# A change to a kernel

A Trainium2 kernel in raw Bass. Each change is traced through the code before it is run; then its result is given, and at the end why.

## The inputs

The reference program's inputs, by name, type and shape:

~~~text
x: float32 [12500, 128]
src: int32 [212500]
dst: int32 [212500]
edge_attr_64: float32 [212500, 64]
edge_weight: float32 [212500]
node_vec: float32 [12500]
L0_gnn_time_w: float32 [32]
L0_gnn_time_b: float32 [32]
L0_gnn_Wq: float32 [128, 128]
L0_gnn_bq: float32 [128]
L0_gnn_Wk: float32 [128, 128]
L0_gnn_bk: float32 [128]
L0_gnn_Wv: float32 [128, 128]
L0_gnn_bv: float32 [128]
L0_gnn_We: float32 [96, 128]
L0_gnn_Wskip: float32 [128, 128]
L0_gnn_bskip: float32 [128]
L1_gnn_gcn_w: float32 [2, 128, 128]
L1_gnn_gcn_b: float32 [2, 128]
L1_gnn_nb_w: float32 [2, 128, 128]
L1_gnn_nb_b: float32 [2, 128]
L1_gnn_self_w: float32 [2, 128, 128]
L1_gnn_self_b: float32 [2, 128]
L1_gnn_att_w: float32 [2, 256, 1]
L1_gnn_att_b: float32 [2, 1]
~~~

## The kernel

This version passes the check below. Parts that the changes do not touch are left out, as marked.

~~~python
from contextlib import ExitStack
import concourse.bass as bass
from concourse import mybir
F32 = mybir.dt.float32
BF16 = mybir.dt.bfloat16
I32 = mybir.dt.int32
U32 = mybir.dt.uint32
ALU = mybir.AluOpType
ACT = mybir.ActivationFunctionType
AX = mybir.AxisListType
P = 128
N, D = 12500, 128
E = 212500
HEADS, CH = 2, 64
MSG, TDIM = 64, 32
LAYERS = 2
NB = -(-N // P)
FULL = N // P
REST = N - FULL * P
EP, EC = 125, E // 125
STREAMS = 5
STEPS = EC // STREAMS
BINS = STREAMS * NB
MAX_TILES = -(-((E + NB * (P - 1)) // P) // 16) * 16
QUADS = MAX_TILES // 4
GROUP = 8
TBL = MAX_TILES + 16
NEG = -1e30
KV = 2 * D + 1
LR = D + 1
R0 = 4 + MSG
R0E = R0 + TDIM
R1 = 2
HW = CH + 1
SB = 7
# ... lines 36 to 43 left out
def is_loop(q):
    return not isinstance(q, int)
def run_steps(eng, peel, total, body):
    for q in range(peel):
        body(q, q % 4)
    fours = (total - peel) // 4
    with eng.Fori(0, fours) as i:
        for r in range(4):
            body(4 * i + (peel + r), (peel + r) % 4)
    for q in range(peel + 4 * fours, total):
        body(q, q % 4)
# ... lines 55 to 59 left out
def wait_used(eng, sem, value):
    if is_loop(value) or value > 0:
        eng.wait_ge(sem, value)
class Chain:
    def __init__(self, eng, sem, base):
        self.eng, self.sem, self.base, self.n = eng, sem, base, 0
    def then(self, instruction):
        instruction.then_inc(self.sem, 1)
        self.n += 1
        self.eng.wait_ge(self.sem, self.base + self.n)
def semaphores(nc, stack, prefix):
    taken = []
    def take(name):
        taken.append(nc.alloc_semaphore(prefix + name))
        return taken[-1]
# ... lines 75 to 80 left out
def build(nc, a, out):
    top = ExitStack()
    with top:
# ... lines 84 to 88 left out
        rec1 = dram("rec1", [MAX_TILES * P, R1], F32)
        btab = [dram("bucket_of_tile0", [TBL], I32), dram("bucket_of_tile1", [TBL], I32)]
        def sb(name, shape, dt, stack=top):
            return stack.enter_context(nc.sbuf_tensor(name, shape, dt))
        c = dict(
            iota=sb("iota", [P, P], F32), icol=sb("icol", [P, 1], F32), ident=sb("ident", [P, P], F32),
# ... lines 95 to 97 left out
        acc = sb("acc", [P, NB, HEADS * HW], F32)
# ... lines 99 to 102 left out
        for key in range(2):
# ... lines 104 to 107 left out
        with ExitStack() as st:
# ... lines 109 to 111 left out
            for l in range(LAYERS):
                with ExitStack() as s2:
                    convolution(nc, s2, c, l, regA, acc, ltab[l], rec1, btab[1])
                with ExitStack() as s2:
                    last = l == LAYERS - 1
# ... lines 117 to 121 left out
        sem = semaphores(nc, st, "i_")
# ... lines 123 to 134 left out
            nc.vector.tensor_copy(c["iota"][:], ii[:])
            nc.vector.tensor_copy(c["icol"][:], ic[:]).then_inc(cast_ready, 1)
            dve.wait_ge(cast_ready, 1)
            nc.vector.tensor_scalar(c["ident"][:], c["iota"][:], c["icol"][:, 0:1], None, ALU.is_equal)
# ... lines 139 to 143 left out
def node_tables(nc, st, a, c, xall, q_all, kvtab, rec0, rec1, acc):
    def sb(name, shape, dt=F32):
        return st.enter_context(nc.sbuf_tensor("n_" + name, shape, dt))
    sem = semaphores(nc, st, "n_")
    w = sb("w", [P, 3, D])
    bias = sb("bias", [P, 3, D])
# ... lines 150 to 155 left out
    psT = st.enter_context(nc.psum_tensor("n_psT", [P, 1024], F32))
    ps = [st.enter_context(nc.psum_tensor(f"n_ps{k}", [P, 1024], F32)) for k in range(3)]
# ... lines 158 to 186 left out
    def _(act):
# ... lines 188 to 191 left out
        for k in range(4):
            act.dma_start(r0[:, k * half:(k + 1) * half, :],
                          fill0[:].rearrange("p t d -> p (t d)").unsqueeze(1).broadcast_to([P, half, GROUP * R0])).then_inc(stored0, 16)
        act.wait_ge(loaded, 64)
        def turn(i):
            wait_used(act, turned, i)
            nc.scalar.copy(xs[:], xall[:, bass.ds(i * SB, SB), :]).then_inc(xs_ready, 1)
            wait_used(act, kv_stored, 16 * i)
            nc.scalar.copy(kv[:, :, 2 * D:KV], nv[:, bass.ds(i * SB, SB), :]).then_inc(nv_ready, 1)
# ... lines 201 to 209 left out
                m = nc.tensor.transpose(psT[:, j * D:(j + 1) * D], xs[:, j, :], c["ident"][:])
# ... lines 211 to 220 left out
    def _(dve):
        dve.wait_ge(small, 96)
        nc.vector.tensor_scalar(bias[:, 0, :], bias[:, 0, :], CH ** -0.5, None, ALU.mult).then_inc(bias_ready, 1)
        dve.wait_ge(bias_ready, 1)
        def turn(i):
            dve.wait_ge(turned, i + 1)
            wait_used(dve, products, i)
            nc.vector.tensor_copy(xT[:].rearrange("p b d -> p (b d)"), psT[:, 0:SB * D]).then_inc(xT_ready, 1)
# ... lines 229 to 233 left out
            nc.vector.scalar_tensor_tensor(q_all[:, bass.ds(i * SB, SB), :], view(0), CH ** -0.5, bb(0),
                                           ALU.mult, ALU.add).then_inc(q_ready, 1)
# ... lines 236 to 238 left out
            nc.vector.tensor_tensor(kv[:, :, D:2 * D], view(2), bb(2), ALU.add).then_inc(kv_ready, 1)
        turns(dve, 1, NSTEP, turn)
def bin_edges(nc, st, a, c, key, rec, btab):
    pre = f"b{key}_"
    def sb(name, shape, dt=F32):
        return st.enter_context(nc.sbuf_tensor(pre + name, shape, dt))
    sem = semaphores(nc, st, pre)
# ... lines 246 to 252 left out
    before = sb("before", [EP, EP], BF16)
    rest = sb("rest", [EP, EP], BF16)
    ones_b = sb("ones_b", [EP, EP], BF16)
    hot = [sb(f"hot{k}", [EP, STREAMS, NB], BF16) for k in range(2)]
# ... lines 257 to 268 left out
    pos = sb("pos", [EP, 4, STREAMS], I32)
    slot = [sb(f"slot{k}", [EP, STREAMS], I32) for k in range(4)]
# ... lines 271 to 276 left out
    hot_ready, hot_used, prep_done = sem("hot_ready"), sem("hot_used"), sem("prep_done")
    start_ready, table_ready, table_stored = sem("start_ready"), sem("table_ready"), sem("table_stored")
    hot2_ready, rank_ready, rank_read = sem("hot2_ready"), sem("rank_ready"), sem("rank_read")
    turn_begun = sem("turn_begun")
    pos_step, slot_ready, payload_ready = sem("pos_step"), sem("slot_ready"), sem("payload_ready")
    message_in = [sem(f"message_in{k}") for k in range(4)]
    scattered = [sem(f"scattered{k}") for k in range(4)]
# ... lines 284 to 288 left out
    def _(sp):
# ... lines 290 to 292 left out
        if key == 0:
            sp.dma_start(times[:], a["edge_weight"].rearrange("(p c) -> p c", p=EP)).then_inc(edges_in, 16)
            msgs = a["edge_attr_64"].rearrange("(p c) d -> p c d", p=EP)
            def turn(i):
                for u in range(4):
                    wait_used(sp, scattered[u], 16 * STREAMS * i)
                    sp.dma_start(recs[u][:, :, 4:R0], msgs[:, bass.ds((4 * i + u) * STREAMS, STREAMS), :]).then_inc(message_in[u], 16)
# ... lines 300 to 304 left out
    def _(pool):
        nc.gpsimd.iota(tid_i[:], [[1, tcols]], base=0, channel_multiplier=tcols).then_inc(tid_ready, 1)
# ... lines 307 to 311 left out
        with pool.Fori(0, quarter) as i:
            for u in range(4):
                pool.wait_ge(slot_ready, 4 * i + (u + 1))
# ... lines 315 to 317 left out
                pool.sem_inc(turn_begun, 1)
                for j in range(STREAMS):
                    nc.gpsimd.indirect_dma_start(
                        out=rec, out_offset=bass.IndirectOffsetOnAxis(slot[u][:, j:j + 1].bitcast(U32), 0),
                        in_=recs[u][:, j, :], in_offset=None).then_inc(scattered[u], 16)
        for u in range(4):
            pool.wait_ge(scattered[u], 16 * STREAMS * quarter)
    @block.scalar
    def _(act):
        act.wait_ge(edges_in, 48 if key == 0 else 32)
        act.wait_ge(prep_done, 1)
        def turn(i):
            for u in range(4):
                wait_used(act, scattered[u], 16 * STREAMS * i)
# ... lines 332 to 343 left out
    def _(pe):
        pe.wait_ge(prep_done, 1)
        nc.tensor.matmul(ps_cnt[0:EP, 0:BINS], ones_b[:], hot[1][:].rearrange("p s b -> p (s b)"), start=True, stop=True).then_inc(hot_used, 1)
        with pe.Fori(0, quarter) as i:
            for u in range(4):
                pe.wait_ge(hot_ready, 4 * i + (u + 1))
# ... lines 350 to 361 left out
    def _(dve):
        dve.wait_ge(edges_in, 48 if key == 0 else 32)
# ... lines 364 to 368 left out
        nc.vector.tensor_copy(iota_b[:], c["iota"][0:EP, 0:NB])
        nc.vector.tensor_scalar(before[:], c["iota"][0:EP, 0:EP], c["icol"][0:EP, 0:1], None, ALU.is_gt)
        nc.vector.tensor_scalar(rest[:], c["iota"][0:EP, 0:EP], c["icol"][0:EP, 0:1], None, ALU.is_le)
        nc.vector.memset(ones_b[:], 1.0)
        ch.then(nc.vector.memset(hot[1][:], 0.0))
        dve.sem_inc(prep_done, 1)
# ... lines 375 to 378 left out
        def count(i):
            for u in range(4):
                wait_used(dve, hot_used, 4 * i + u)
                one_hot(u % 2, 4 * i + u).then_inc(hot_ready, 1)
# ... lines 383 to 396 left out
        dve.sem_inc(start_ready, 1)
        dve.wait_ge(tid_ready, 1)
        ch.then(nc.vector.tensor_copy(tid[:], tid_i[:]))
        ch.then(nc.vector.tensor_tensor(ended[:], bins[0:111, 2, :].unsqueeze(1).broadcast_to([111, tcols, NB]),
                                        tid[:].unsqueeze(2).broadcast_to([111, tcols, NB]), ALU.is_le))
        ch.then(nc.vector.tensor_reduce(bt[:], ended[:], AX.X, ALU.add))
        nc.vector.tensor_scalar(bt_i[:], bt[:], float(NB - 1), None, ALU.min).then_inc(table_ready, 1)
        def rank(i):
            for u in range(4):
                q = 4 * i + u
                one_hot(u % 2, q).then_inc(hot2_ready, 1)
                dve.wait_ge(hot2_ready, q + 1)
                dve.wait_ge(rank_ready, q + 1)
                nc.vector.tensor_tensor(hit[:].rearrange("p s b -> p (s b)"), hot[u % 2][:].rearrange("p s b -> p (s b)"),
                                        ps_pos[0:EP, 0:BINS], ALU.mult).then_inc(rank_read, 1)
                dve.wait_ge(rank_read, q + 1)
# ... lines 413 to 424 stand in the diff
    def sb(name, shape, dt=F32):
        return st.enter_context(nc.sbuf_tensor("a_" + name, shape, dt))
    sem = semaphores(nc, st, "a_")
    def ps(name, width=512):
        return st.enter_context(nc.psum_tensor("a_" + name, [P, width], F32))
    we = sb("we", [MSG + TDIM, D])
    tw = sb("tw", [P, TDIM])
    tb = sb("tb", [P, TDIM])
    brow = sb("brow", [1, TBL], I32)
    ball = sb("ball", [P, TBL], I32)
    pen = sb("pen", [P, TBL])
    rec = [sb(f"rec{k}", [P, GROUP, R0E]) for k in range(2)]
    g = [sb(f"g{k}", [P, 4, KV]) for k in range(4)]
    hot = [sb(f"hot{k}", [P, 4, P]) for k in range(4)]
    miss = [sb(f"miss{k}", [P, 4, P]) for k in range(4)]
    hotT = [sb(f"hotT{k}", [P, 4 * P]) for k in range(4)]
    eaT = [sb(f"eaT{k}", [MSG + TDIM, 4 * P]) for k in range(2)]
# ... lines 442 to 444 left out
    zz = sb("zz", [P, GROUP, TDIM])
    za = sb("za", [P, GROUP, TDIM])
    kk = sb("kk", [P, 4, D])
    qk = sb("qk", [P, 4, D])
    vv = [sb(f"vv{k}", [P, 4, D]) for k in range(2)]
    score = [sb(f"score{k}", [P, 4, HEADS]) for k in range(2)]
    sc = sb("sc", [P, 4, HEADS, P])
    tmax = sb("tmax", [P, 4, HEADS])
    mx = [sb(f"mx{k}", [P, 5, HEADS]) for k in range(2)]
    old = sb("old", [P, 4, HEADS])
    penq = [sb(f"penq{k}", [P, 4]) for k in range(4)]
    dd = [sb(f"dd{k}", [P, 2, 4, HEADS]) for k in range(2)]
    ex = [sb(f"ex{k}", [P, 2, 4, HEADS]) for k in range(2)]
    wv = [sb(f"wv{k}", [P, 4, HEADS, HW]) for k in range(2)]
    psET, psE, psHT, psQ = ps("psET"), ps("psE"), ps("psHT"), ps("psQ")
    psX, psA = ps("psX", 1024), ps("psA", 1024)
    small, table_in, pen_step, pen_ready, turn_begun = sem("small"), sem("table_in"), sem("pen_step"), sem("pen_ready"), sem("turn_begun")
    rec_in = [sem(f"rec_in{k}") for k in range(2)]
    gathered = [sem(f"gathered{k}") for k in range(4)]
    miss_ready, hot_ready, angle_ready, enc_ready = sem("miss_ready"), sem("hot_ready"), sem("angle_ready"), sem("enc_ready")
    ea_turned, eaT_ready, hot_turned, hotT_ready = sem("ea_turned"), sem("eaT_ready"), sem("hot_turned"), sem("hotT_ready")
    e_ready, qg_ready, vv_ready, qk_ready, sc_ready = sem("e_ready"), sem("qg_ready"), sem("vv_ready"), sem("qk_ready"), sem("sc_ready")
    sc_turned, tmax_ready, mx_ready, m_ready, dd_ready = sem("sc_turned"), sem("tmax_ready"), sem("mx_ready"), sem("m_ready"), sem("dd_ready")
    ex_ready, wv_ready, sum_ready, added, pen_in = sem("ex_ready"), sem("wv_ready"), sem("sum_ready"), sem("added"), sem("pen_in")
    enc_step, abs_ready, score_ready, mx_step = sem("enc_step"), sem("abs_ready"), sem("score_ready"), sem("mx_step")
    block = st.enter_context(nc.Block())
    PSM = 2 * HEADS * HW + 8
    def sums(i):
        at = 512 * (i // 2) + (i % 2) * HEADS * HW
        return psA[:, at:at + HEADS * HW]
    def front_of(q):
        return q // 2 + 1 if isinstance(q, int) else None
    groups = QUADS // 2
    TOTAL = QUADS + 2
    def fronts(q, r):
        if r % 2:
            return None
        if isinstance(q, int):
            f = q // 2 + 1
            return (f, f % 2) if f < groups else None
        return ("loop", (r // 2 + 1) % 2)
    def steps(eng, body, lead=None):
# ... lines 487 to 497 left out
    def live(q):
        return is_loop(q) or 0 <= q < QUADS
# ... lines 500 to 502 left out
    def _(sp):
        sp.dma_start(we[0:MSG, :], a["L0_gnn_We"][TDIM:TDIM + MSG, :]).then_inc(small, 16)
        sp.dma_start(we[MSG:MSG + TDIM, :], a["L0_gnn_We"][0:TDIM, :]).then_inc(small, 16)
        sp.dma_start(tw[:], a["L0_gnn_time_w"].rearrange("(o d) -> o d", o=1).broadcast_to([P, TDIM])).then_inc(small, 16)
        sp.dma_start(tb[:], a["L0_gnn_time_b"].rearrange("(o d) -> o d", o=1).broadcast_to([P, TDIM])).then_inc(small, 16)
        sp.dma_start(brow[:], btab.rearrange("(o d) -> o d", o=1)).then_inc(table_in, 16)
        sp.dma_start(ball[:], btab.rearrange("(o d) -> o d", o=1).broadcast_to([P, TBL])).then_inc(table_in, 16)
        r0 = rec0.rearrange("(g p t) d -> g p t d", p=P, t=GROUP)
        def load(f, s):
            sp.dma_start(rec[s][:, :, 0:R0], r0[bass.ds(f, 1), :, :, :].rearrange("o p t d -> (o p) t d")).then_inc(rec_in[s], 16)
        load(0, 0)
        load(1, 1)
# ... lines 515 to 521 stand in the diff
            reload(2 * i + 3, 1)
    @block.gpsimd
    def _(pool):
        def front(f, s, k, loop):
            pool.wait_ge(rec_in[s], 16 * k + 16)
            for h in range(2):
# ... lines 528 to 543 stand in the diff
            front(2 * i + 2, 0, i + 1, True)
            front(2 * i + 3, 1, i + 1, True)
    @block.scalar
    def _(act):
        def front(f, s, q, first):
            act.wait_ge(angle_ready, f + 1)
            nc.scalar.activation(za[:], zz[:], ACT.Abs).then_inc(abs_ready, 1)
            act.wait_ge(abs_ready, f + 1)
            nc.scalar.activation(rec[s][:, :, R0:R0E], za[:], ACT.Sin, bias=c["half_pi"][:, 0:1], scale=-1.0).then_inc(enc_ready, 1)
            for h in range(2):
                r = 2 * s + h
                act.wait_ge(ea_turned, 2 * f + (h + 1))
                if not first:
                    act.wait_ge(e_ready, 2 * f + (h - 1))
                nc.scalar.copy(eaT[h][:], psET[0:MSG + TDIM, :]).then_inc(eaT_ready, 1)
# ... lines 559 to 567 stand in the diff
                front(f, (r // 2 + 1) % 2, q, False)
            if live(q + 2):
                turned_hot(q + 2, (r + 2) % 4)
        front(0, 0, 0, True)
        turned_hot(0, 0)
        turned_hot(1, 1)
        steps(act, body)
    @block.tensor
    def _(pe):
        def front(f, s):
            for h in range(2):
                r = 2 * s + h
                if h == 0:
                    pe.wait_ge(enc_ready, f + 1)
                wait_used(pe, eaT_ready, 2 * f + h)
                for j in range(4):
                    m = nc.tensor.transpose(psET[0:MSG + TDIM, j * P:(j + 1) * P], rec[s][:, 4 * h + j, 4:R0E], c["ident"][:])
                m.then_inc(ea_turned, 1)
        def turn_hot(q, r):
            pe.wait_ge(hot_ready, q + 1)
            wait_used(pe, hotT_ready, q)
            for j in range(4):
                m = nc.tensor.transpose(psHT[:, j * P:(j + 1) * P], hot[r][:, j, :], c["ident"][:])
            m.then_inc(hot_turned, 1)
        def edge_and_query(q, r):
            pe.wait_ge(eaT_ready, q + 1)
            wait_used(pe, vv_ready, q)
            for j in range(4):
                m = nc.tensor.matmul(psE[:, j * D:(j + 1) * D], eaT[r % 2][:, j * P:(j + 1) * P], we[:], start=True, stop=True)
            m.then_inc(e_ready, 1)
            pe.wait_ge(hotT_ready, q + 1)
            wait_used(pe, qk_ready, q)
            _, bs = nc.values_load_multi_w_load_instructions(brow[0:1, bass.ds(4 * q, 4)], engines=[mybir.EngineType.PE],
                                                             min_val=0, max_val=NB - 1, skip_runtime_bounds_check_because="the table is clamped to the last bucket")
            for j in range(4):
                m = nc.tensor.matmul(psQ[:, j * D:(j + 1) * D], hotT[r][:, j * P:(j + 1) * P], q_all[:, bass.ds(bs[j], 1), :].rearrange("p o d -> p (o d)"),
# ... lines 604 to 616 stand in the diff
                for j in range(4):
                    m = nc.tensor.matmul(psA[:, PSM + 2 * j:PSM + 2 * j + 2], hotT[p][:, j * P:(j + 1) * P], mx[p % 2][:, j + 1, :], start=True, stop=True)
# ... lines 619 to 624 stand in the diff
                    m = nc.tensor.matmul(sums(j), hot[p][:, j, :], wv[p % 2][:, j, :, :].rearrange("p h w -> p (h w)"), start=True, stop=True)
                m.then_inc(sum_ready, 1)
            if f is not None:
                front(f, (r // 2 + 1) % 2)
            if live(q + 2):
                turn_hot(q + 2, (r + 2) % 4)
        pe.wait_ge(small, 64)
        pe.wait_ge(table_in, 32)
        front(0, 0)
# ... lines 634 to 638 left out
    def _(dve):
        def front(f, s, k, q):
            for h in range(2):
                r = 2 * s + h
                dve.wait_ge(gathered[r], 64 * k + 64)
                m = nc.vector.tensor_tensor(rel[:, 4 * h:4 * h + 4], g[r][:, :, 2 * D], rec[s][:, 4 * h:4 * h + 4, 0], ALU.subtract)
            cs = Chain(dve, enc_step, 6 * f)
            cs.then(m)
            tw_b = tw[:].unsqueeze(1).broadcast_to([P, GROUP, TDIM])
            cs.then(nc.vector.tensor_tensor(arg[:], rel[:].unsqueeze(2).broadcast_to([P, GROUP, TDIM]), tw_b, ALU.mult))
            cs.then(nc.vector.tensor_tensor(arg[:], arg[:], tb[:].unsqueeze(1).broadcast_to([P, GROUP, TDIM]), ALU.add))
            cs.then(nc.vector.tensor_scalar(cyc[:], arg[:], INV_TWO_PI, MAGIC, ALU.mult, ALU.add))
            cs.then(nc.vector.tensor_scalar(cyc[:], cyc[:], MAGIC, None, ALU.subtract))
            cs.then(nc.vector.scalar_tensor_tensor(arg[:], cyc[:], -TWO_PI_HI, arg[:], ALU.mult, ALU.add))
            wait_used(dve, enc_ready, f)
            nc.vector.scalar_tensor_tensor(zz[:], cyc[:], -TWO_PI_LO, arg[:], ALU.mult, ALU.add).then_inc(angle_ready, 1)
        def one_hot(q, r):
            if is_loop(q) or q >= 4:
                dve.wait_ge(sum_ready, q - 3)
            h = r % 2
            nc.vector.tensor_tensor(hot[r][:], rec[r // 2][:, 4 * h:4 * h + 4, 2:3].broadcast_to([P, 4, P]),
                                    c["iota"][:].unsqueeze(1).broadcast_to([P, 4, P]), ALU.is_equal).then_inc(hot_ready, 1)
        def scores(q, r):
            e4 = psE[:].rearrange("p (t d) -> p t d", d=D)
            dve.wait_ge(e_ready, q + 1)
            nc.vector.tensor_tensor(kk[:], e4, g[r][:, :, 0:D], ALU.add)
            if is_loop(q) or q >= 2:
                dve.wait_ge(wv_ready, q - 1)
            nc.vector.tensor_tensor(vv[r % 2][:], e4, g[r][:, :, D:2 * D], ALU.add).then_inc(vv_ready, 1)
            dve.wait_ge(vv_ready, q + 1)
            dve.wait_ge(qg_ready, q + 1)
            nc.vector.tensor_tensor(qk[:], kk[:], psQ[:].rearrange("p (t d) -> p t d", d=D), ALU.mult).then_inc(qk_ready, 1)
# ... lines 671 to 702 stand in the diff
            nc.vector.tensor_tensor(wv[r % 2][:, :, :, 0:CH], vv[r % 2][:].rearrange("p t (h d) -> p t h d", h=HEADS),
                                    e.unsqueeze(3).broadcast_to([P, 4, HEADS, CH]), ALU.mult)
            nc.vector.tensor_copy(wv[r % 2][:, :, :, CH], e).then_inc(wv_ready, 1)
        def add(q, r):
            dve.wait_ge(table_in, 32)
            _, bs = nc.values_load_multi_w_load_instructions(brow[0:1, bass.ds(4 * q, 4)], engines=[mybir.EngineType.DVE],
                                                             min_val=0, max_val=NB - 1, skip_runtime_bounds_check_because="the table is clamped to the last bucket")
            dve.wait_ge(sum_ready, q + 1)
            for j in range(4):
                for h in range(HEADS):
                    n = HEADS * j + h
                    dve.wait_ge(added, 8 * q + max(n, 1))
                    at = acc[:, bass.ds(bs[j], 1), h * HW:(h + 1) * HW].rearrange("p o w -> p (o w)")
                    nc.vector.scalar_tensor_tensor(at, at, ex[r % 2][:, 1, j, h:h + 1], sums(j)[:, h * HW:(h + 1) * HW],
                                                   ALU.mult, ALU.add).then_inc(added, 1)
        def body(q, r, f):
            if live(q):
# ... lines 720 to 737 stand in the diff
        nc.vector.memset(mx[1][:], NEG)
        cp.then(nc.vector.tensor_copy(pen[:], ball[:]))
        cp.then(nc.vector.tensor_tensor(pen[:, 1:TBL], ball[:, 1:TBL], ball[:, 0:TBL - 1], ALU.not_equal))
        cp.then(nc.vector.memset(pen[:, 0:1], 1.0))
        cp.then(nc.vector.tensor_scalar(pen[:], pen[:], NEG, None, ALU.mult))
        dve.sem_inc(pen_ready, 1)
        dve.sem_inc(added, 1)
        front(0, 0, 0, 0)
        one_hot(0, 0)
        one_hot(1, 1)
        steps(dve, body)
def node_stage(nc, st, a, c, kind, layer, xall, s1_all, acc, ltab, out):
    pre = f"s{layer}_"
    def sb(name, shape, dt=F32):
        return st.enter_context(nc.sbuf_tensor(pre + name, shape, dt))
    sem = semaphores(nc, st, pre)
    prepare = kind != "last"
    W = [P, SB, D]
# ... lines 756 to 764 left out
    if prepare:
        w = sb("w", [P, 3, D])
        hT, dg, trow, s1 = sb("hT", W), sb("dg", W), sb("trow", [P, SB, LR]), sb("s1", [P, 2, SB])
        attb = sb("attb", [P, 1])
        zeros = sb("zeros", [P, SB, HEADS * HW])
    psT = st.enter_context(nc.psum_tensor(pre + "psT", [P, 1024], F32))
    ps = [st.enter_context(nc.psum_tensor(pre + f"ps{k}", [P, 1024], F32)) for k in range(3)]
# ... lines 772 to 778 left out
    spread, spread_read, support_ready, stored, s2_ready = sem("spread"), sem("spread_read"), sem("support_ready"), sem("stored"), sem("s2_ready")
# ... lines 780 to 783 left out
    def _(sp):
        def vec(dst, src):
            sp.dma_start(dst, src.broadcast_to(list(dst.shape))).then_inc(small, 16)
# ... lines 787 to 794 left out
        if prepare:
# ... lines 796 to 803 left out
            with sp.Fori(0, NSTEP) as i:
                sp.wait_ge(s2_ready, i + 1)
                sp.wait_ge(support_ready, i + 1)
                sp.dma_start(lt[:, bass.ds(i * SB, SB), :], trow[:]).then_inc(stored, 16)
# ... lines 808 to 821 left out
    def _(act):
        if kind == "attn":
            act.wait_ge(xin, 32)
        def turn(i):
            if kind == "attn":
                wait_used(act, h_ready, i)
                nc.scalar.copy(xs[:], xall[:, bass.ds(i * SB, SB), :]).then_inc(x_copied, 1)
            if kind != "mid":
                act.wait_ge(var_ready, i + 1)
                nc.scalar.activation(st_[:, 3, :], st_[:, 2, :], ACT.Sqrt, bias=c["eps"][:, 0:1], scale=1.0 / D).then_inc(sd_ready, 1)
            if prepare:
                act.wait_ge(products, i + 1)
                wait_used(act, stored, 16 * i)
                nc.scalar.copy(trow[:, :, 0:D], view(ps[2])).then_inc(support_ready, 1)
                act.wait_ge(spread, i + 1)
                nc.scalar.copy(s1_all[:, bass.ds(i * SB, SB), :], view(psT)).then_inc(spread_read, 1)
        turns(act, 1, NSTEP, turn)
    @block.tensor
    def _(pe):
# ... lines 841 to 843 left out
        def turn(i):
# ... lines 845 to 848 left out
                    m = nc.tensor.transpose(psT[:, j * D:(j + 1) * D], xs[:, j, :], c["ident"][:])
# ... lines 850 to 856 left out
                m = nc.tensor.transpose(psT[:, j * D:(j + 1) * D], h_[:, j, :], c["ident"][:])
# ... lines 858 to 867 left out
            m.then_inc(spread, 1)
        turns(pe, 1, NSTEP, turn)
    @block.vector
    def _(dve):
# ... lines 872 to 875 left out
        def turn(i):
            cs = Chain(dve, step, K * i)
            here = bass.ds(i * SB, SB)
            def norm(final):
# ... lines 880 to 883 left out
                nc.vector.tensor_reduce(st_[:, 2, :], sq[:], AX.X, ALU.add).then_inc(var_ready, 1)
                dve.wait_ge(sd_ready, i + 1)
                cs.then(nc.vector.reciprocal(st_[:, 0, :], st_[:, 3, :]))
                nc.vector.tensor_tensor(final, r_[:], st_[:, 0, :].unsqueeze(2).broadcast_to(W), ALU.mult).then_inc(h_ready, 1)
                dve.wait_ge(h_ready, i + 1)
            if kind == "attn":
# ... lines 890 to 896 left out
                nc.vector.tensor_copy(hT[:].rearrange("p b d -> p (b d)"), psT[:, 0:SB * D]).then_inc(xT_ready, 1)
# ... lines 898 to 914 left out
            if prepare:
                nc.vector.tensor_copy(acc[:, here, :], zeros[:])
                dve.wait_ge(h_turned, i + 1)
                nc.vector.tensor_copy(hT[:].rearrange("p b d -> p (b d)"), psT[:, 0:SB * D]).then_inc(hT_ready, 1)
                dve.wait_ge(products, i + 1)
                for k in range(2):
# ... lines 921 to 923 left out
                    if k == 0:
                        cs.then(nc.vector.tensor_reduce(s1[:, 0, :], sq[:], AX.X, ALU.add))
                        nc.vector.tensor_tensor(dg[:], c["ident"][:].unsqueeze(1).broadcast_to(W),
                                                s1[:, 0, :].unsqueeze(2).broadcast_to(W), ALU.mult).then_inc(dg_ready, 1)
                    else:
                        cs.then(nc.vector.tensor_reduce(s1[:, 1, :], sq[:], AX.X, ALU.add))
                wait_used(dve, stored, 16 * i)
                nc.vector.tensor_scalar(trow[:, :, D], s1[:, 1, :], attb[:, 0:1], None, ALU.add).then_inc(s2_ready, 1)
            assert cs.n == K, (kind, cs.n)
        turns(dve, 1, NSTEP, turn)
def convolution(nc, st, c, layer, s1_all, acc, ltab, rec1, btab):
    pre = f"c{layer}_"
    def sb(name, shape, dt=F32):
# ... lines 937 to 943 stand in the diff
    gate_in = [sb(f"gate_in{k}", [P, 4]) for k in range(2)]
# ... lines 945 to 992 stand in the diff
            pe.wait_ge(hot_ready, q + 1)
            if is_loop(q) or q >= 2:
                pe.wait_ge(added, 4 * q - 3)
            for j in range(4):
                m = nc.tensor.matmul(psA[r % 2][:, j * D:(j + 1) * D], hot[r % 2][:, j, :], g[r][:, j, 0:D], start=True, stop=True)
            m.then_inc(sum_ready, 1)
        run_steps(pe, 2, QUADS, body)
    @block.vector
    def _(dve):
        def buckets(q):
            dve.wait_ge(table_in, 16)
            _, bs = nc.values_load_multi_w_load_instructions(brow[0:1, bass.ds(4 * q, 4)], engines=[mybir.EngineType.DVE],
                                                             min_val=0, max_val=NB - 1, skip_runtime_bounds_check_because="the table is clamped to the last bucket")
            return bs
        def gates(q, r, k):
            bs = buckets(q)
# ... lines 1009 to 1039 stand in the diff
            body(q, q, 0)
        fours = (QUADS - 2) // 4
        with dve.Fori(0, fours) as i:
            for r in range(4):
                body(4 * i + (2 + r), (2 + r) % 4, i if r < 2 else i + 1)
        for q in range(2 + 4 * fours, QUADS + 2):
            body(q, q % 4, q // 4)
_INS = ["x", "src", "dst", "edge_attr_64", "edge_weight", "node_vec"] + [
    f"L0_gnn_{n}" for n in ("time_w", "time_b", "Wq", "bq", "Wk", "bk", "Wv", "bv", "We", "Wskip", "bskip")] + [
    f"L1_gnn_{n}" for n in ("gcn_w", "gcn_b", "nb_w", "nb_b", "self_w", "self_b", "att_w", "att_b")]
# ... lines 1050 to 1064 left out
~~~

## The check

Each version is built for the chip and then run in the instruction-level simulator with its race detector on. The run must end, and the outputs must be finite and agree with the reference within bounds. A version can fail by a data race, a semaphore race, a deadlock, NaN or inf, wrong values, a read of memory that it has not written, or a refusal by the build. The simulator fills memory that was never written with NaN and refuses most reads of bytes that still belong to an earlier tile.

## Change 1, to the kernel above

~~~diff
--- before.py
+++ after.py
@@ -413,12 +413,19 @@
                 cs = Chain(dve, pos_step, 16 * i + 4 * u)
                 cs.then(nc.vector.tensor_reduce(posf[:], hit[:], AX.X, ALU.add))
                 cs.then(nc.vector.tensor_copy(pos[:, 0, :], posf[:]))
-                nc.vector.tensor_scalar(pos[:, 1, :], pos[:, 0, :], P - 1, 3, ALU.bitwise_and, ALU.logical_shift_left)
-                cs.then(nc.vector.tensor_scalar(pos[:, 2, :], pos[:, 0, :], 7, GROUP - 1, ALU.logical_shift_right, ALU.bitwise_and))
-                nc.vector.tensor_scalar(pos[:, 3, :], pos[:, 0, :], ~(P * GROUP - 1), None, ALU.bitwise_and)
-                cs.then(nc.vector.tensor_tensor(pos[:, 1, :], pos[:, 1, :], pos[:, 2, :], ALU.bitwise_or))
-                wait_used(dve, scattered[u], 16 * STREAMS * i)
-                nc.vector.tensor_tensor(slot[u][:], pos[:, 1, :], pos[:, 3, :], ALU.bitwise_or).then_inc(slot_ready, 1)
+                if key == 0:
+                    nc.vector.tensor_scalar(pos[:, 1, :], pos[:, 0, :], P - 1, 3, ALU.bitwise_and, ALU.logical_shift_left)
+                    cs.then(nc.vector.tensor_scalar(pos[:, 2, :], pos[:, 0, :], 7, GROUP - 1, ALU.logical_shift_right, ALU.bitwise_and))
+                    nc.vector.tensor_scalar(pos[:, 3, :], pos[:, 0, :], ~(P * GROUP - 1), None, ALU.bitwise_and)
+                    cs.then(nc.vector.tensor_tensor(pos[:, 1, :], pos[:, 1, :], pos[:, 2, :], ALU.bitwise_or))
+                    wait_used(dve, scattered[u], 16 * STREAMS * i)
+                    nc.vector.tensor_tensor(slot[u][:], pos[:, 1, :], pos[:, 3, :], ALU.bitwise_or).then_inc(slot_ready, 1)
+                else:
+                    cs.then(nc.vector.tensor_scalar(pos[:, 1, :], pos[:, 0, :], P - 1, None, ALU.bitwise_and))
+                    cs.then(nc.vector.tensor_scalar(pos[:, 2, :], pos[:, 0, :], 7, None, ALU.logical_shift_right))
+                    wait_used(dve, scattered[u], 16 * STREAMS * i)
+                    nc.vector.scalar_tensor_tensor(slot[u][:], pos[:, 1, :], float(MAX_TILES), pos[:, 2, :],
+                                                   ALU.mult, ALU.add).then_inc(slot_ready, 1)
                 assert cs.n == 4
         turns(dve, 1, quarter, rank)
 def attention(nc, st, a, c, q_all, acc, kvtab, rec0, btab):
@@ -515,7 +522,6 @@
         def reload(f, s):
             sp.wait_ge(ea_turned, 2 * f - 2)
             sp.wait_ge(hot_ready, 2 * f - 2)
-            sp.wait_ge(miss_ready, 2 * f - 2)
             load(f, s)
         with sp.Fori(0, (groups - 2) // 2) as i:
             reload(2 * i + 2, 0)
@@ -528,16 +534,11 @@
                 r = 2 * s + h
                 if loop:
                     pool.wait_ge(vv_ready, 2 * f + (h - 3))
-                    pool.wait_ge(sc_ready, 2 * f + (h - 3))
                 pool.sem_inc(turn_begun, 1)
                 for j in range(4):
                     idx = rec[s][:, 4 * h + j, 1:2].bitcast(U32)
                     nc.gpsimd.indirect_dma_start(out=g[r][:, j, :], out_offset=None, in_=kvtab,
                                                  in_offset=bass.IndirectOffsetOnAxis(idx, 0)).then_inc(gathered[r], 16)
-                for j in range(4):
-                    m = nc.gpsimd.tensor_scalar(miss[r][:, j, :], c["iota"][:], rec[s][:, 4 * h + j, 2:3], 1.0,
-                                                ALU.is_equal, ALU.subtract)
-                m.then_inc(miss_ready, 1)
         front(0, 0, 0, False)
         front(1, 1, 0, False)
         with pool.Fori(0, (groups - 2) // 2) as i:
@@ -559,9 +560,19 @@
         def turned_hot(q, r):
             act.wait_ge(hot_turned, q + 1)
             nc.scalar.copy(hotT[r][:], psHT[:]).then_inc(hotT_ready, 1)
+            nc.scalar.activation(miss[r][:], hot[r][:], ACT.Copy, bias=NEG, scale=-NEG).then_inc(miss_ready, 1)
+        def masked(q, r):
+            act.wait_ge(score_ready, q + 1)
+            act.wait_ge(miss_ready, q + 1)
+            wait_used(act, sc_turned, q)
+            for j in range(4):
+                for h in range(HEADS):
+                    m = nc.scalar.activation(sc[:, j, h, :], miss[r][:, j, :], ACT.Identity, bias=score[r % 2][:, j, h:h + 1], scale=1.0)
+            m.then_inc(sc_ready, 1)
         def body(q, r, f):
+            if live(q):
+                masked(q, r)
             if live(q - 1):
-                act.wait_ge(pen_ready, 1)
                 wait_used(act, dd_ready, q)
                 nc.scalar.activation(ex[(r - 1) % 2][:], dd[(r - 1) % 2][:], ACT.Exp).then_inc(ex_ready, 1)
             if f is not None:
@@ -604,13 +615,6 @@
                                      start=True, stop=True)
             m.then_inc(qg_ready, 1)
         def body(q, r, f):
-            if live(q):
-                pe.wait_ge(sc_ready, q + 1)
-                wait_used(pe, tmax_ready, q)
-                for j in range(4):
-                    for h in range(HEADS):
-                        m = nc.tensor.transpose(psX[:, (2 * j + h) * P:(2 * j + h + 1) * P], sc[:, j, h, :], c["ident"][:])
-                m.then_inc(sc_turned, 1)
             if live(q - 1):
                 p = (r - 1) % 4
                 wait_used(pe, mx_ready, q)
@@ -619,6 +623,13 @@
                 m.then_inc(m_ready, 1)
             if live(q + 1):
                 edge_and_query(q + 1, (r + 1) % 4)
+            if live(q):
+                pe.wait_ge(sc_ready, q + 1)
+                wait_used(pe, tmax_ready, q)
+                for j in range(4):
+                    for h in range(HEADS):
+                        m = nc.tensor.transpose(psX[:, (2 * j + h) * P:(2 * j + h + 1) * P], sc[:, j, h, :], c["ident"][:])
+                m.then_inc(sc_turned, 1)
             if live(q - 1):
                 wait_used(pe, wv_ready, q)
                 for j in range(4):
@@ -671,32 +682,28 @@
             dve.wait_ge(qk_ready, q + 1)
             nc.vector.tensor_reduce(score[r % 2][:].rearrange("p t h -> p (t h)"), qk[:].rearrange("p t (h d) -> p (t h) d", h=HEADS),
                                     AX.X, ALU.add).then_inc(score_ready, 1)
-            dve.wait_ge(score_ready, q + 1)
-            dve.wait_ge(miss_ready, q + 1)
-            wait_used(dve, sc_turned, q)
-            for h in range(HEADS):
-                m = nc.vector.scalar_tensor_tensor(sc[:, :, h, :], miss[r][:], -NEG,
-                                                   score[r % 2][:, :, h:h + 1].broadcast_to([P, 4, P]), ALU.mult, ALU.add)
-            m.then_inc(sc_ready, 1)
         def maxima(q, r):
             m_, prev = mx[r % 2], mx[(r + 1) % 2]
+            cs = Chain(dve, mx_step, 5 * q)
             nc.vector.tensor_copy(penq[r][:], pen[:, bass.ds(4 * q, 4)])
-            cs = Chain(dve, mx_step, 8 * q)
             cs.then(nc.vector.tensor_copy(m_[:, 0, :], prev[:, 4, :]))
             dve.wait_ge(sc_turned, q + 1)
             nc.vector.tensor_reduce(tmax[:].rearrange("p t h -> p (t h)"), psX[:].rearrange("p (t d) -> p t d", d=P), AX.X, ALU.max).then_inc(tmax_ready, 1)
             dve.wait_ge(tmax_ready, q + 1)
-            for j in range(4):
-                cs.then(nc.vector.scalar_tensor_tensor(m_[:, j + 1, :], m_[:, j, :], penq[r][:, j:j + 1], tmax[:, j, :], ALU.add, ALU.max))
-            dve.sem_inc(mx_ready, 1)
+            for h in range(HEADS):
+                m = nc.vector.tensor_tensor_scan(m_[:, 1:5, h], penq[r][:], tmax[:, :, h], m_[:, 0, h:h + 1], ALU.add, ALU.max)
+            m.then_inc(mx_ready, 1)
+        def exponents(q, r):
+            m_ = mx[r % 2]
+            cs = Chain(dve, mx_step, 5 * q + 1)
+            dve.wait_ge(mx_ready, q + 1)
             cs.then(nc.vector.tensor_tensor(old[:], m_[:, 0:4, :], penq[r][:].unsqueeze(2).broadcast_to([P, 4, HEADS]), ALU.add))
-            nc.vector.tensor_tensor(dd[r % 2][:, 1, :, :], old[:], m_[:, 1:5, :], ALU.subtract)
+            cs.then(nc.vector.tensor_tensor(dd[r % 2][:, 1, :, :], old[:], m_[:, 1:5, :], ALU.subtract))
             dve.wait_ge(m_ready, q + 1)
             cs.then(nc.vector.tensor_tensor(dd[r % 2][:, 0, :, :].rearrange("p t h -> p (t h)"), score[r % 2][:].rearrange("p t h -> p (t h)"),
                                             psA[:, PSM:PSM + 8], ALU.subtract))
-            cs.then(nc.vector.tensor_scalar(dd[r % 2][:], dd[r % 2][:], 0.0, None, ALU.min))
+            cs.then(nc.vector.tensor_scalar(dd[r % 2][:, 0, :, :], dd[r % 2][:, 0, :, :], 0.0, None, ALU.min))
             dve.sem_inc(dd_ready, 1)
-            assert cs.n == 8
         def weigh(q, r):
             dve.wait_ge(ex_ready, q + 1)
             e = ex[r % 2][:, 0, :, :]
@@ -720,18 +727,17 @@
                 scores(q, r)
             if live(q - 1):
                 maxima(q - 1, (r - 1) % 4)
-            if f is not None:
-                s = (r // 2 + 1) % 2
-                k = f // 2 if isinstance(f, int) else None
-                if k is None:
-                    k = (f - s) // 2
-                front(f, s, k, q)
             if live(q - 2):
                 add(q - 2, (r - 2) % 4)
             if live(q - 1):
-                weigh(q - 1, (r - 1) % 4)
+                exponents(q - 1, (r - 1) % 4)
+            if f is not None:
+                s = (r // 2 + 1) % 2
+                front(f, s, f // 2 if isinstance(f, int) else (f - s) // 2, q)
             if live(q + 2):
                 one_hot(q + 2, (r + 2) % 4)
+            if live(q - 1):
+                weigh(q - 1, (r - 1) % 4)
         dve.wait_ge(small, 64)
         dve.wait_ge(table_in, 32)
         cp = Chain(dve, pen_step, 0)
@@ -937,7 +943,8 @@
         return st.enter_context(nc.sbuf_tensor(pre + name, shape, dt))
     sem = semaphores(nc, st, pre)
     brow = sb("brow", [1, TBL], I32)
-    rec = [sb(f"rec{k}", [P, GROUP, R1]) for k in range(2)]
+    records = sb("records", [P, MAX_TILES, R1])
+    rec = [sb(f"rec{k}", [P, 4, R1]) for k in range(4)]
     g = [sb(f"g{k}", [P, 4, LR]) for k in range(4)]
     junk = sb("junk", [P, 8, P])
     z = [sb(f"z{k}", [P, 4]) for k in range(2)]
@@ -945,48 +952,45 @@
     gate = [sb(f"gate{k}", [P, 4]) for k in range(2)]
     hot = [sb(f"hot{k}", [P, 4, P]) for k in range(2)]
     psA = [st.enter_context(nc.psum_tensor(pre + f"psA{k}", [P, 512], F32)) for k in range(2)]
-    table_in, turn_begun = sem("table_in"), sem("turn_begun")
-    rec_in = [sem(f"rec_in{k}") for k in range(2)]
+    table_in, records_in, rec_ready, turn_begun = sem("table_in"), sem("records_in"), sem("rec_ready"), sem("turn_begun")
     gathered = [sem(f"gathered{k}") for k in range(4)]
     z_ready, gate_in_ready, gate_ready, hot_ready, sum_ready, added = (
         sem("z_ready"), sem("gate_in_ready"), sem("gate_ready"), sem("hot_ready"), sem("sum_ready"), sem("added"))
     block = st.enter_context(nc.Block())
-    groups = QUADS // 2
     @block.sync
     def _(sp):
+        sp.dma_start(records[:], rec1.rearrange("(p t) d -> p t d", p=P)).then_inc(records_in, 16)
         sp.dma_start(brow[:], btab.rearrange("(o d) -> o d", o=1)).then_inc(table_in, 16)
-        r1 = rec1.rearrange("(g p t) d -> g p t d", p=P, t=GROUP)
-        def load(f, s):
-            sp.dma_start(rec[s][:], r1[bass.ds(f, 1), :, :, :].rearrange("o p t d -> (o p) t d")).then_inc(rec_in[s], 16)
-        load(0, 0)
-        load(1, 1)
-        with sp.Fori(0, (groups - 2) // 2) as i:
-            for s in range(2):
-                sp.wait_ge(hot_ready, 4 * i + (2 * s + 2))
-                load(2 * i + (2 + s), s)
     @block.gpsimd
     def _(pool):
-        def gather(q, r, k):
-            s = r // 2
-            if r % 2 == 0:
-                pool.wait_ge(rec_in[s], 16 * k + 16)
+        def body(q, r):
+            pool.wait_ge(rec_ready, q + 1)
+            if is_loop(q) or q >= 4:
+                pool.wait_ge(sum_ready, q - 3)
             pool.sem_inc(turn_begun, 1)
             for j in range(4):
-                idx = rec[s][:, 4 * (r % 2) + j, 0:1].bitcast(U32)
                 nc.gpsimd.indirect_dma_start(out=g[r][:, j, :], out_offset=None, in_=ltab,
-                                             in_offset=bass.IndirectOffsetOnAxis(idx, 0)).then_inc(gathered[r], 16)
-        for q in range(4):
-            gather(q, q, 0)
-        with pool.Fori(0, QUADS // 4 - 1) as i:
-            for r in range(4):
-                pool.wait_ge(sum_ready, 4 * i + (r + 1))
-                gather(None, r, i + 1)
+                                             in_offset=bass.IndirectOffsetOnAxis(rec[r][:, j, 0:1].bitcast(U32), 0)).then_inc(gathered[r], 16)
+        run_steps(pool, 4, QUADS, body)
     @block.scalar
     def _(act):
+        def take(q, r):
+            nc.scalar.copy(rec[r][:], records[:, bass.ds(4 * q, 4), :]).then_inc(rec_ready, 1)
         def body(q, r):
             act.wait_ge(gate_in_ready, q + 1)
             nc.scalar.activation(gate[r % 2][:], gate_in[r % 2][:], ACT.Sigmoid).then_inc(gate_ready, 1)
-        run_steps(act, 0, QUADS, body)
+            if is_loop(q) or q + 4 < QUADS:
+                act.wait_ge(hot_ready, q + 1)
+                take(q + 4, r)
+        act.wait_ge(records_in, 16)
+        for q in range(4):
+            take(q, q)
+        last = QUADS - 4
+        with act.Fori(0, last // 4) as i:
+            for r in range(4):
+                body(4 * i + r, r)
+        for q in range(last, QUADS):
+            body(q, q % 4)
     @block.tensor
     def _(pe):
         def body(q, r):
@@ -1009,31 +1013,32 @@
             dve.wait_ge(gathered[r], 64 * k + 64)
             for j in range(4):
                 s1 = s1_all[:, bass.ds(bs[j], 1), :].rearrange("p o d -> p (o d)")
-                m = nc.vector.scalar_tensor_tensor(junk[:, 4 * (r % 2) + j, :], c["iota"][:], rec[r // 2][:, 4 * (r % 2) + j, 1:2], s1,
+                m = nc.vector.scalar_tensor_tensor(junk[:, 4 * (r % 2) + j, :], c["iota"][:], rec[r][:, j, 1:2], s1,
                                                    ALU.is_equal, ALU.mult, accum_out=z[r % 2][:, j:j + 1])
             m.then_inc(z_ready, 1)
             dve.wait_ge(z_ready, q + 1)
             nc.vector.tensor_tensor(gate_in[r % 2][:], z[r % 2][:], g[r][:, :, D], ALU.add).then_inc(gate_in_ready, 1)
-        def spread(q, r):
-            dve.wait_ge(gate_ready, q + 1)
-            for j in range(4):
-                m = nc.vector.tensor_scalar(hot[r % 2][:, j, :], c["iota"][:], rec[r // 2][:, 4 * (r % 2) + j, 1:2],
-                                            gate[r % 2][:, j:j + 1], ALU.is_equal, ALU.mult)
-            m.then_inc(hot_ready, 1)
-        def add(q, r):
-            bs = buckets(q)
-            dve.wait_ge(sum_ready, q + 1)
-            for j in range(4):
-                dve.wait_ge(added, 4 * q + (j + 1))
-                at = acc[:, bass.ds(bs[j], 1), 0:D].rearrange("p o d -> p (o d)")
-                nc.vector.tensor_tensor(at, at, psA[r % 2][:, j * D:(j + 1) * D], ALU.add).then_inc(added, 1)
         def body(q, r, k):
             if is_loop(q) or q < QUADS:
                 gates(q, r, k)
-            if is_loop(q) or q >= 2:
-                add(q - 2, (r - 2) % 4)
-            if is_loop(q) or 1 <= q <= QUADS:
-                spread(q - 1, (r - 1) % 4)
+            spreads = is_loop(q) or 1 <= q <= QUADS
+            adds = is_loop(q) or q >= 2
+            if adds:
+                bs = buckets(q - 2)
+                dve.wait_ge(sum_ready, q - 1)
+            if spreads:
+                dve.wait_ge(gate_ready, q)
+            for j in range(4):
+                if adds:
+                    dve.wait_ge(added, 4 * (q - 2) + (j + 1))
+                    at = acc[:, bass.ds(bs[j], 1), 0:D].rearrange("p o d -> p (o d)")
+                    nc.vector.tensor_tensor(at, at, psA[r % 2][:, j * D:(j + 1) * D], ALU.add).then_inc(added, 1)
+                if spreads:
+                    p = (r - 1) % 4
+                    m = nc.vector.tensor_scalar(hot[p % 2][:, j, :], c["iota"][:], rec[p][:, j, 1:2],
+                                                gate[p % 2][:, j:j + 1], ALU.is_equal, ALU.mult)
+            if spreads:
+                m.then_inc(hot_ready, 1)
         dve.wait_ge(table_in, 16)
         dve.sem_inc(added, 1)
         for q in range(2):
~~~

### Trace

1. Hunks in order.
- bin_edges: `key == 1` gets a new `slot[u]` formula; `pos`, `pos_step`.
- attention SP: drops the `miss_ready` wait.
- attention Pool: drops the `sc_ready` wait and the `miss` writes.
- attention ACT: `turned_hot` writes `miss[r]` from `hot[r]`; new `masked` writes `sc`; `pen_ready` wait dropped.
- attention PE: `sc` transposes into `psX` move after `edge_and_query`.
- attention DVE: `maxima` uses a scan; new `exponents`; `mx_step` stride 8 to 5; body reordered.
- convolution: `records` [128, MAX_TILES, 2], four `rec` slots filled by ACT `take`; `rec_ready`, `records_in`; DVE add and spread interleaved.

2. Constants. NB = 98. (212500 + 98·127)//128 = 1757, so MAX_TILES = 1760, QUADS = 440. `records` takes 1760·2·4 = 14080 bytes a partition; the convolution's total cannot be formed from the printed lines.

3. Slot formula. slot = (pos & 127)·1760 + (pos >> 7), at most 225279, below 2^24 and so exact in fp32 arithmetic. `(p t) d -> p t d` with p = 128 reads row p·1760 + t, which matches. Two chain steps before and two in the branch give `cs.n == 4`. The prefill of `rec1` is in lines left out.

4. `miss` values. `hot·(-NEG) + NEG` gives 0 for hot = 1 and -1e30 for hot = 0; `masked` adds `score`. The old form was (hot−1)·1e30 + score, the same. Bias is an immediate for Copy and a [P,1] pointer for Identity; the Trainium skill, "ScalarE: Activation LUTs", allows both forms.

5. Is ACT's read of `hot[r]` for tile q ordered after its write? It follows `act.wait_ge(hot_turned, q + 1)`, and PE waited `hot_ready >= q + 1` before those transposes. Closed by that chain.

6. Is that read ordered before `one_hot(q+4)` rewrites `hot[r]`? `one_hot` waits `sum_ready >= q + 1`. The sum for q sits in PE body q+1, after `pe.wait_ge(sc_ready, ...)` for q in body q. `sc_ready` q+1 comes from `masked(q)`, which waited `miss_ready >= q + 1`. The read had completed.

7. `miss[r]` rewrite. `turned_hot(q+4)` runs in ACT body q+2. `masked(q+1)` waited `sc_turned >= q + 1`, which PE raised after `sc_ready >= q + 1`. So the reads of `masked(q)` are known complete.

8. `score[r % 2]` now has an ACT reader. `scores(q+2)` rewrites it in DVE body q+2; `maxima(q)` in body q+1 waited `sc_turned >= q + 1`, which follows `masked(q)`. The DVE read in `exponents(q)` is a chained instruction, also in body q+1. Both close.

9. `sc` and `psX`. `masked(q)` waits `sc_turned >= q`; the PE transposes wait `sc_ready >= q + 1` and `tmax_ready >= q`. Each side has its wait.

10. `mx_step` counts. Tile 0: `maxima` base 0 reaches 1; `exponents` base 1 reaches 2, 3, 4, 5. Tile 1 starts at 5, tile 439 at 2195. They agree. The `penq` copy precedes the chained copy on the same queue, as it did before.

11. Scan. State = max(penq[j] + state, tmax[j]), initial `m_[:, 0, h]`, which matches the removed loop if the operand order is as written; the Trainium skill does not say what the order is. All operands start at partition 0. `mx_ready` sits on the h = 1 scan, and `exponents` waits for it. The clamp on `dd[:, 1]` is dropped: m[j+1] ≥ m[j] + pen[j] = old, so the difference is at most 0. The smallest is about -2e30, finite.

12. `psA` bank use. `sums(0..1)` lie at columns 0 to 259, `sums(2..3)` at 512 to 771. PSM = 268, so columns 268 to 275 are in bank 0 with `sums(0..1)`. The Trainium skill, "PSUM — Partial Sum Buffer", states that two engines on one bank and quadrant collide even at different columns.

13. PE writes PSM for tile t in PE body t+1 after only `wait_used(pe, mx_ready, t+1)`, then raises `m_ready`. Who reads bank 0 at that time? In the old DVE body t+1, `maxima(t)` included `dve.wait_ge(m_ready, q + 1)` and ran before `add(t-1)`, so the PE write had completed before `add` read `sums(j)`.

14. New DVE body t+1: `scores(t+1)`, `maxima(t)`, `add(t-1)`, `exponents(t)`. The `m_ready` wait is now in `exponents`, after `add`. For t = 1, body 2: the scan raises `mx_ready` to 2. PE, in body 2, passes its wait and issues four matmuls into `psA[:, 268:276]`. DVE enters `add(0)`: waits `table_in >= 32`, `sum_ready >= 1` (raised in PE body 1), `added >= 1`, then reads `sums(0)[:, 0:65]`, bank 0, all 128 partitions.

15. Does anything order the two? The waits in `add` concern PE body 1 only. PE's write waits for nothing that `add(0)` raises; `added` is not waited for on PE in the printed attention lines, which here are complete between kernel text and diff. Both start from the same `mx_ready` increment. A TensorE write and a VectorE read on bank 0 are unordered, on every trip from t = 1 to 439.

16. Other `psA` pairs. The sums for t wait `wv_ready >= t + 1`; `weigh(t)` comes after `add(t-1)` and `exponents(t)`, so the sum write follows those reads. The PSM write for t+1 follows `mx_ready`, a body later than the `exponents(t)` read.

17. Deadlock in attention? DVE body q: `scores(q)` needs PE body q−1's `edge_and_query`; `maxima(q-1)` needs `sc_turned >= q`, PE body q−1, which needs `masked(q-1)`, fed by DVE body q−1. ACT `front` needs `angle_ready` from DVE body q and `ea_turned` from PE body q, whose sum needs `weigh(q-1)`; that needs `ex_ready`, raised before ACT's `front`. `one_hot(q+2)` needs `sum_ready >= q - 1`, PE body q−1. No cycle.

18. Removed waits. SP's `miss_ready` and Pool's `sc_ready` guarded Pool's `miss` work, now gone. `pen_ready` guarded nothing ACT reads; `dd_ready` still gates the Exp.

19. Convolution. `take(q+4)` rewrites `rec[r]` after `gate_in_ready >= q + 1` (gathers for q landed, `gates` done) and `hot_ready >= q + 1` (spread q done). Spread q is in DVE body q+1 after `gates(q+1)`, which needs only `rec_ready >= q + 2`, taken earlier. last = 436: 109 loop trips take up to tile 439. `hot[p % 2]` is rewritten after `sum_ready >= q - 1` covers tile q−3. `psA[r % 2]` has the parity of q−2. The index words in `rec[..., 0]` pass through an fp32 ScalarE copy as tiny bit patterns; the Trainium skill does not say whether Copy keeps them, a possible later fault.

20. Weighing. No build refusal follows from the printed lines; the scan's strided operands are a small unknown. Attention runs before convolution, so the unordered bank 0 pair of steps 14 and 15 is met first, at body 2, and it lacks ordering on every schedule. The index copy comes later and is only possible. The forecast is a PSUM bank conflict reported as a race.

Verdict before the run: it fails with a data race (chance of passing: 14 in 100).

### Result

The version failed with a data race.

~~~text
PsumBankConflict: PSUM bank conflict (core 0): DVE READ(a_psA) and the earlier PE WRITE(a_psA) both use PSUM bank 6, partitions 0-31, and nothing orders them: the earlier instruction is PE instruction #2520 and engine DVE is only synchronized with PE instructions through #2512.
Prior Instruction I-2228 :  PE Matmult out=[dt.float32@a_psA_set+274:[[1024, 128], [1, 2]]] in=[dt.float32@a_mx1_set+8:[[10, 128], [1, 2]], dt.float32@a_hotT1_set+384:[[512, 128], [1, 128]]] start_tensor_calc=True stop_tensor_calc=True tile_size=(128, 128) tile_position=(0, 0)  update:S[a_m_ready]++1
Current Instruction I-2837 : DVE TensorScalarPtr out=[dt.float32@acc_set:R[DVE_tmp_2835][[12740, 128], [1, 65]]] in=[dt.float32@acc_set:R[DVE_tmp_2835][[12740, 128], [1, 65]], dt.float32@a_ex0_set+8:[[16, 128], [1, 1]], dt.float32@a_psA_set:[[1024, 128], [1, 65]]] op0=AluOpType.mult reverse0=False op1=AluOpType.add reverse1=False apply_transpose=False is_tensor_scalar_addr=False is_scalar_tensor_tensor=True is_tensor_tensor_scan=False negate_second_output=False  update:S[a_added]++1
~~~

## Trying a fix

Steps 14 and 15 found it: `a_psA_set+274` is `PSM + 2 * 3`, PE #2520 of four raising `a_m_ready`; DVE's `add` reads from `a_psA_set`, synchronized only through #2512. `add` must follow the `m_ready` wait. No PSUM bank is free for PSM.

~~~diff
--- before.py
+++ after.py
@@ -694,4 +694,5 @@
                 m = nc.vector.tensor_tensor_scan(m_[:, 1:5, h], penq[r][:], tmax[:, :, h], m_[:, 0, h:h + 1], ALU.add, ALU.max)
             m.then_inc(mx_ready, 1)
+            dve.wait_ge(m_ready, q + 1)
         def exponents(q, r):
             m_ = mx[r % 2]
@@ -700,5 +701,4 @@
             cs.then(nc.vector.tensor_tensor(old[:], m_[:, 0:4, :], penq[r][:].unsqueeze(2).broadcast_to([P, 4, HEADS]), ALU.add))
             cs.then(nc.vector.tensor_tensor(dd[r % 2][:, 1, :, :], old[:], m_[:, 1:5, :], ALU.subtract))
-            dve.wait_ge(m_ready, q + 1)
             cs.then(nc.vector.tensor_tensor(dd[r % 2][:, 0, :, :].rearrange("p t h -> p (t h)"), score[r % 2][:].rearrange("p t h -> p (t h)"),
                                             psA[:, PSM:PSM + 8], ALU.subtract))
~~~

The wait at the end of `maxima` puts all four PSM writes before `add` and still before the read in `exponents`. The next PSM write follows a later `mx_ready`, hence those reads. PE reaches the matmuls needing only `mx_ready` and work from earlier DVE bodies, so no cycle arises, and no count changes. The convolution has not been shown to run; its fp32 copy of index words is the main remaining risk. Chance of passing: 80 in 100.

The patched version passed the check.

The pass confirms that the moved wait clears the reported conflict and that no cycle arises; the patched version was not run on a chip. This is a cure. It gives up the overlap of the PSM matmuls with `add`. "`add` must follow the `m_ready` wait" is too strong: PE could wait for `added` before those matmuls. "Needing only `mx_ready`" omits waits on ACT such as `pe.wait_ge(enc_ready, f + 1)`; the conclusion stands. That argument also rested on lines left out: the body of `steps` and PE's lines after `front(0, 0)`.

## Why change 1 failed

The rule is in the Trainium skill, "PSUM — Partial Sum Buffer": two engines may not access one bank and quadrant at once, even at disjoint columns. Before the change, the `m_ready` wait inside `maxima` protected `add`.

A chip would be harmed where the accesses overlap: that page reports `PSUM_COLLISION` and mostly wrong reads (not run).

The trace in hindsight. Steps 13 to 15 decided it and named the reported pair. Their "bank 0" is `psA`'s first bank, bank 6 in the message.

Step 15's "complete between kernel text and diff" is false: the body of `steps` and PE's lines after `front(0, 0)` are left out. PE's `front`, `turn_hot`, `edge_and_query` and `body` are complete, and none of them waits for `added`. Steps 17 and 20 also rested on left-out lines (`steps`, the order of the stages), and step 3 left the `rec1` prefill open. Step 19's "needs only `rec_ready >= q + 2`" is too narrow: `gates(q + 1)` also waits for `table_in`, and Pool's gather for tile q+1 also waits `sum_ready >= q - 2`; both are met by earlier work, so its conclusion stands.

The patched version keeps the scan of step 11 and the ScalarE index copy of step 19, so neither fails in the simulator; on a chip, not run.

To carry over. When a wait is moved into another function or a loop body is reordered, list every PSUM access that used to follow that wait, and check it by bank and quadrant rather than by column against the other engines' accesses.
